# A change to a kernel

A Trainium2 kernel in raw Bass. Each change is traced through the code before it is run; then its result is given, and at the end why.

## The inputs

The reference program's inputs, by name, type and shape:

~~~text
x: float32 [8, 1, 224, 224]
L0_tok_W: float32 [256, 49]
L0_tok_b: float32 [256]
L0_tok_pos: float32 [1, 1024, 256]
L0_attn_w_qkv: float32 [768, 256]
L0_attn_b_qkv: float32 [768]
L0_attn_w_proj: float32 [256, 256]
L0_attn_b_proj: float32 [256]
L0_attn_scale: float32 []
L0_attn_riem_scale: float32 []
L0_attn_grassman_scale: float32 []
L0_attn_bn_gamma: float32 [24]
L0_attn_bn_beta: float32 [24]
L0_attn_bn_mean: float32 [24]
L0_attn_bn_var: float32 [24]
L0_attn_conv_w: float32 [8, 24]
L0_attn_conv_b: float32 [8]
L0_ffn_gamma: float32 [256]
L0_ffn_beta: float32 [256]
L0_ffn_Wr: float32 [256, 8]
L0_ffn_br: float32 [8]
L0_ffn_W1: float32 [8, 256, 512]
L0_ffn_b1: float32 [8, 512]
L0_ffn_W2: float32 [8, 512, 256]
L0_ffn_b2: float32 [8, 256]
~~~

## The kernel

This version passes the check below. Parts that the changes do not touch are left out, as marked.

~~~python
from contextlib import ExitStack
import concourse.bass as bass
from concourse import mybir
F32 = mybir.dt.float32
F16 = mybir.dt.float16
ALU = mybir.AluOpType
ACT = mybir.ActivationFunctionType
AX_X = mybir.AxisListType.X
ds = bass.ds
P = 128
B = 8
N = 1024
C = 256
H = 8
HD = C // H
NT = N // P
TILES = B * NT
CK = C // P
PD = 49
E = 8
F = 512
# ... lines 22 to 29 stand in the diff
    def __init__(self, sem, per=1, credit=0):
        self.sem, self.per, self.credit = sem, per, credit
    def start(self, eng):
        eng.sem_inc(self.sem, self.per * self.credit)
    def done(self, t):
        return (t + (1 + self.credit)) * self.per
    def freed(self, t, depth):
        assert depth <= self.credit
        return (t + (1 + self.credit - depth)) * self.per
class Maker:
    def __init__(self, nc, ctx, prefix):
        self.nc, self.ctx, self.prefix = nc, ctx, prefix
    def sb(self, name, shape, dt=F32):
        return self.ctx.enter_context(self.nc.sbuf_tensor(f"{self.prefix}_{name}", shape, dt))
    def ps(self, name, shape, dt=F32):
        return self.ctx.enter_context(self.nc.psum_tensor(f"{self.prefix}_{name}", shape, dt))
    def count(self, name, per=1, credit=0):
        return Count(self.ctx.enter_context(self.nc.semaphore(f"{self.prefix}_{name}")), per, credit)
def embed_and_project(nc, a, dr, hs):
    with ExitStack() as ctx:
# ... lines 50 to 81 left out
        weights = m.count("weights", 16 * 6)
# ... lines 83 to 111 left out
        block = ctx.enter_context(nc.Block())
# ... lines 113 to 119 left out
        def load_patches(eng, b, half):
            c = slice(half * N // 2, (half + 1) * N // 2)
            eng.dma_start(pat[:, c], a["pat"][b if isinstance(b, int) else ds(b, 1), :, c]).then_inc(pat_in[half].sem, 16)
        @block.sync
        def _(sp):
            load_patches(sp, 0, 0)
            load_patches(sp, 0, 1)
            sp.dma_start(tok_w[:], a["tok_w"]).then_inc(weights.sem, 16)
            sp.dma_start(pos_b[:], a["pos"]).then_inc(weights.sem, 16)
            sp.dma_start(tok_b[:], a["tok_b"]).then_inc(weights.sem, 16)
            sp.dma_start(w_qkv[:], a["w_qkv"]).then_inc(weights.sem, 16)
# ... lines 131 to 162 left out
        def _(pool):
            nc.gpsimd.memset(mhalf[:], -0.5).then_inc(half_ready.sem, 1)
            nc.gpsimd.memset(eps[:], EPS).then_inc(half_ready.sem, 1)
            pool.wait_ge(half_ready.sem, 2)
            with pool.Fori(0, TILES // 4) as quad:
                for t in range(4):
                    T = quad * 4 + t
                    pool.wait_ge(mv_done.sem, mv_done.done(T))
                    nc.gpsimd.tensor_tensor(veps[:, t:t + 1], mv[:, t, 1:2], eps[:], ALU.add).then_inc(ve_done.sem, 1)
                    pool.wait_ge(ve_done.sem, ve_done.done(T))
                    nc.gpsimd.tensor_tensor(rstd[:, t:t + 1], veps[:, t:t + 1], mhalf[:], ALU.pow).then_inc(rstd_done.sem, 1)
        @block.scalar
        def _(act):
# ... lines 176 to 189 left out
            def body(b, first, last):
                for t in range(NT):
                    if t in (0, 4) and not last:
                        act.wait_ge(tok_mm.sem, tok_mm.done(b * NT + t + 3))
                        load_patches(act, b + 1, t // 4)
                    if t < NT - 1 or not last:
                        z_t(*at(b, t + 1))
                    if t or not first:
                        qk_t(*at(b, t - 1))
                    if t == 0:
                        act.wait_ge(qk_done.sem, qk_done.done(b * NT))
                        act.wait_ge(top_store.sem, top_store.freed(b, 1))
                        nc.scalar.copy(top[:], qk[0:HD, 0, :]).then_inc(top_done.sem, 1)
# ... lines 203 to 206 left out
        def _(dve):
# ... lines 208 to 255 left out
            def body(b, first, last):
                for t in range(NT):
                    tail(*at(b, t))
                    if t < NT - 1 or not last:
                        z_low(*at(b, t + 1))
                    if t < NT - 2 or not last:
                        normed(*at(b, t + 2))
                    if t < NT - 3 or not last:
                        head(*at(b, t + 3))
                    if t or not first:
                        low_part(*at(b, t - 1))
# ... lines 267 to 275 left out
        def _(pe):
# ... lines 277 to 315 left out
            def body(b, first, last):
                for t in range(NT):
                    qkv(*at(b, t))
                    if t < NT - 1 or not last:
                        z_t(*at(b, t + 1))
                    if t or not first:
                        grams(*at(b, t - 1))
                    if t < NT - 4 or not last:
                        tokens(*at(b, t + 4))
# ... lines 325 to 330 left out
def orthonormal_operands(nc, a, dr):
    with ExitStack() as ctx:
# ... lines 333 to 349 left out
        rden = m.sb("rden", [P, HD])
# ... lines 351 to 357 left out
        ps = [m.ps(f"ps{k}", [P, 512]) for k in range(4)]
# ... lines 359 to 369 left out
        rden_done = m.count("rden_done")
        w_done = m.count("w_done")
        ot_done = m.count("ot_done")
# ... lines 373 to 379 left out
        rh_done = m.count("rh_done")
        rl_done = m.count("rl_done")
        mm = m.count("mm", credit=16)
# ... lines 383 to 385 left out
        block = ctx.enter_context(nc.Block())
        @block.sync
        def _(sp):
# ... lines 389 to 429 left out
        def _(pool):
# ... lines 431 to 455 left out
        def _(dve):
            lo_o.start(dve)
            dve.wait_ge(loaded.sem, loaded.done(0))
            for step in range(HD + LAG):
# ... lines 460 to 470 left out
                if n > 0:
                    dve.wait_ge(piv_done.sem, j + 1)
                    nc.vector.reciprocal(rpiv[:, j:j + 1], piv[:, j:j + 1]).then_inc(rpiv_done.sem, 1)
# ... lines 474 to 478 left out
                if n > 0:
                    dve.wait_ge(rpiv_done.sem, j + 1)
                    nc.vector.tensor_scalar(lcol[:, j, j + 1:HD], g[:, j, j + 1:HD], rpiv[:, j:j + 1], None,
                                            ALU.mult).then_inc(col_done.sem, 1)
                if i >= 0 and k > 0:
                    dve.wait_ge(rbeta_done.sem, i + 1)
                    nc.vector.scalar_tensor_tensor(den[:, i:i + 1], rbeta[:, i:i + 1], piv[:, i:i + 1], top[:, i, i:i + 1],
                                                   ALU.mult, ALU.subtract).then_inc(den_done.sem, 1)
                    nc.vector.scalar_tensor_tensor(w[:, 0:k], g[:, i, i + 1:HD], rbeta[:, i:i + 1], top[:, i, i + 1:HD],
                                                   ALU.mult, ALU.subtract).then_inc(w_done.sem, 1)
                if n > 0:
                    dve.wait_ge(col_done.sem, j + 1)
                    og = outer_g[:, 0:n * n].rearrange("p (i k) -> p i k", i=n)
                    nc.vector.tensor_tensor(og, lcol[:, j, j + 1:HD].unsqueeze(2).broadcast_to([P, n, n]),
                                            g[:, j:j + 1, j + 1:HD].broadcast_to([P, n, n]), ALU.mult).then_inc(og_done.sem, 1)
                if i >= 0 and k > 0:
                    dve.wait_ge(den_done.sem, i + 1)
                    nc.vector.reciprocal(rden[:, i:i + 1], den[:, i:i + 1]).then_inc(rden_done.sem, 1)
# ... lines 497 to 500 left out
                if i >= 0 and k > 0:
                    ot = outer_t[:, 0:k * k].rearrange("p (i k) -> p i k", i=k)
                    dve.wait_ge(rden_done.sem, i + 1)
                    dve.wait_ge(w_done.sem, i + 1)
                    nc.vector.scalar_tensor_tensor(ot, top[:, i + 1:HD, i:i + 1].broadcast_to([P, k, k]), rden[:, i:i + 1],
                                                   w[:, 0:k].unsqueeze(1).broadcast_to([P, k, k]), ALU.mult, ALU.mult
                                                   ).then_inc(ot_done.sem, 1)
                    dve.wait_ge(ot_done.sem, i + 1)
# ... lines 509 to 512 left out
            nc.vector.tensor_tensor(lt[:].rearrange("p k i -> p i k"), li[:], rbeta[:].unsqueeze(2).broadcast_to([P, HD, HD]),
                                    ALU.mult).then_inc(out_done.sem, 1)
            with dve.Fori(0, B // 2) as b2:
                for s in range(2):
                    b = b2 * 2 + s
                    dve.wait_ge(rt_in[s].sem, rt_in[s].done(b2))
                    dve.wait_ge(mm.sem, mm.done(8 * b - 1))
                    nc.vector.tensor_scalar(rt_hi[:], rt[:, s], GR, None, ALU.mult).then_inc(rh_done.sem, 1)
                    dve.wait_ge(rh_done.sem, rh_done.done(b))
                    nc.vector.scalar_tensor_tensor(rt_lo[:], rt[:, s], GR, rt_hi[:], ALU.mult, ALU.subtract
                                                   ).then_inc(rl_done.sem, 1)
# ... lines 524 to 531 left out
        def _(act):
            with act.Fori(0, B // 2) as b2:
                for s in range(2):
                    b = b2 * 2 + s
                    act.wait_ge(stores[s].sem, stores[s].freed(b2, 1))
                    for x in range(4):
                        for h in range(2):
                            act.wait_ge(mm.sem, mm.done(b * 8 + (2 * x + h)))
                            nc.scalar.copy(hi[:, s, x, h * 512:(h + 1) * 512], ps[(2 * x + h) % 4][:]).then_inc(hi_o.sem, 1)
        @block.tensor
        def _(pe):
            mm.start(pe)
            with pe.Fori(0, B // 2) as b2:
                for s in range(2):
                    b = b2 * 2 + s
                    pe.wait_ge(qt_in[s].sem, qt_in[s].done(b2))
                    pe.wait_ge(rl_done.sem, rl_done.done(b))
                    for x in range(4):
                        for h in range(2):
                            pe.wait_ge(lo_o.sem, lo_o.freed(b * 8 + (2 * x + h), 4))
                            c = slice(h * 512, (h + 1) * 512)
                            g = x % 2 * 2 + x // 2
                            for n, (r, part) in enumerate(((rt_hi, 0), (rt_hi, 1), (rt_lo, 0))):
                                last = pe.matmul(ps[(2 * x + h) % 4][:], r[:, g, :], qt[:, s, part, x, c], start=(n == 0), stop=(n == 2))
                            last.then_inc(mm.sem, 1)
def attention(nc, a, dr, hs):
    with ExitStack() as ctx:
        m = Maker(nc, ctx, "p3")
        NB = B * NT
        ident = m.sb("ident", [P, P])
        w_proj = m.sb("w_proj", [P, CK, C])
        b_proj = m.sb("b_proj", [P, 1, C])
        mix_w = m.sb("mix_w", [P, 3, H])
# ... lines 565 to 634 stand in the diff
            body(0, True, False)
            with eng.Fori(1, NB - 1) as blk:
                body(blk, False, False)
            body(NB - 1, False, True)
# ... lines 639 to 749 stand in the diff
                ins.then_inc(fold, 1)
                dve.wait_ge(fold, steps[0])
            dve.wait_ge(consts.sem, consts.done(0))
# ... lines 753 to 759 stand in the diff
            for n, w in ((2, 0), (3, 1)):
                link(nc.vector.tensor_tensor(cw[:, w], mix_w[:], coef[:, n].unsqueeze(2).broadcast_to([P, 3, H]), ALU.mult))
# ... lines 762 to 778 stand in the diff
            def shift(s, g):
                c = slice(g % 2, g % 2 + 1)
                dve.wait_ge(mx_done.sem, mx_done.done(2 * s + 1))
                nc.vector.tensor_scalar(mxc[:, c], mx[:, g % 2, 0:1], mx[:, g % 2, 1:2], const_x[:], ALU.max, ALU.add
# ... lines 783 to 927 stand in the diff
        NB = B * N // 512
        TB = 512 // P
        HT = F // P
        ident = m.sb("ident", [P, P])
        norm = m.sb("norm", [P, 2, CK])
        w_r = m.sb("w_r", [P, CK, E])
        b_r = m.sb("b_r", [P, E])
        b1 = m.sb("b1", [P, E, HT])
        b2 = m.sb("b2", [E, C])
        iota = m.sb("iota", [P, E])
        half = m.sb("half", [P, TB])
# ... lines 939 to 973 left out
        consts = m.count("consts", 16 * 7)
# ... lines 975 to 980 left out
        pool_set = m.count("pool_set")
# ... lines 982 to 1005 left out
        gh_done = m.count("gh_done", credit=4)
        gl_done = m.count("gl_done", credit=4)
# ... lines 1008 to 1011 left out
        block = ctx.enter_context(nc.Block())
        def blocks(eng, body):
            with eng.Fori(0, NB - 1) as blk:
                body(blk, False)
            body(NB - 1, True)
# ... lines 1017 to 1024 left out
        def _(sp):
# ... lines 1026 to 1032 left out
            def body(blk, last):
                if not last:
                    sp.wait_ge(acc_done.sem, acc_done.done(blk * YU + (TB - 1)))
                    sp.dma_start(hc[:], hs[:, ds(blk * TB + TB, TB), :]).then_inc(hc_in.sem, 16)
                sp.wait_ge(acc_done.sem, acc_done.done(blk * YU + (YU - 1)))
                sp.dma_start(out[ds(blk * TB, TB)].rearrange("t p c -> p t c"), o[:]).then_inc(stored.sem, 16)
# ... lines 1039 to 1041 left out
        def _(pool):
# ... lines 1043 to 1080 left out
        def _(act):
            gt_done.start(act)
            gh_done.start(act)
            def scaled(blk, c):
# ... lines 1085 to 1087 left out
                nc.scalar.activation(xf[:, c, :], ps_x[:], ACT.Identity, bias=norm[:, 1, c:c + 1],
                                     scale=norm[:, 0, c:c + 1]).then_inc(xf_done.sem, 1)
# ... lines 1090 to 1095 left out
            def high_part(blk):
                act.wait_ge(xf_done.sem, xf_done.done(2 * blk + 1))
                act.wait_ge(h_mm.sem, h_mm.freed(blk * (4 * E), 1))
                nc.scalar.copy(x_hi[:], xf[:]).then_inc(x_hi_done.sem, 1)
# ... lines 1100 to 1119 left out
            def body(blk, last):
                hidden(blk, 0)
                for e in range(E):
                    if e < E - 1:
                        hidden(blk, e + 1)
                    if not last and e in steps:
                        steps[e](blk + 1)
            blocks(act, body)
        @block.vector
        def _(dve):
# ... lines 1130 to 1158 left out
            def normalised(blk):
                hold(xt_mm, xt_mm.freed(2 * blk + 1, 2))
                centred(2 * blk + 1, z, xh, xh_done)
# ... lines 1162 to 1196 left out
            def low(blk, e):
# ... lines 1198 to 1226 left out
            def body(blk, last):
# ... lines 1228 to 1243 left out
        def _(pe):
# ... lines 1245 to 1269 left out
            def hidden(blk, e):
                if not isinstance(blk, int) or blk == 0:
                    wait_parts(pe, e)
                for t in range(HT):
                    u = blk * (4 * E) + (4 * e + t)
                    pe.wait_ge(gh_done.sem, gh_done.freed(u, 4))
# ... lines 1276 to 1282 left out
            def outputs(blk, e):
                for t in range(TB):
                    u = blk * YU + (4 * (e + 1) + t)
                    pe.wait_ge(acc_done.sem, acc_done.freed(u, 2))
# ... lines 1287 to 1290 left out
                    if t == 0:
                        pe.wait_ge(gl_done.sem, gl_done.done(blk * (4 * E) + (4 * e + 3)))
# ... lines 1293 to 1299 left out
            pe.wait_ge(consts.sem, consts.done(0))
            for k in sorted(steps):
                steps[k](0)
            def body(blk, last):
                pe.wait_ge(x_lo_done.sem, x_lo_done.done(blk))
                hidden(blk, 0)
                pe.wait_ge(gt_done.sem, gt_done.done(blk))
                outputs(blk, -1)
                for e in range(E):
                    if e < E - 1:
                        hidden(blk, e + 1)
                    outputs(blk, e)
                    if not last and e in steps:
                        steps[e](blk + 1)
            blocks(pe, body)
def program(nc, a, out):
    with ExitStack() as ctx:
# ... lines 1317 to 1325 left out
        dr = {
# ... lines 1327 to 1340 left out
def kernel(**inputs):
# ... lines 1342 to 1348 left out
    laid = {
        "pat": x,
        "tok_w": i["tok_W"].T,
        "pos": i["tok_pos"].reshape(NT, P, C).transpose(1, 0, 2),
        "tok_b": rows(i["tok_b"]),
        "w_qkv": i["attn_w_qkv"].T.reshape(CK, P, 3 * C).transpose(1, 0, 2),
        "b_qkv": rows(i["attn_b_qkv"]),
        "ident": np.eye(P, dtype=np.float32),
    }
    heads = [g * 4 + pr * 2 + hp for pr in range(2) for g in range(2) for hp in range(2)]
    kinds = lambda v: np.repeat(v.reshape(3, H)[:, heads].T, GS, axis=0)
    laid |= {
        "w_proj": i["attn_w_proj"].T.reshape(CK, P, C).transpose(1, 0, 2),
        "b_proj": rows(i["attn_b_proj"]).reshape(P, 1, C),
        "mix_w": np.repeat(i["attn_conv_w"].reshape(H, 3, H)[:, :, heads].transpose(2, 1, 0), GS, axis=0),
        "bn": np.stack([kinds(i["attn_bn_" + k]) for k in ("gamma", "beta", "mean", "var")]
# ... lines 1365 to 1370 stand in the diff
        "w_r": i["ffn_Wr"].reshape(CK, P, E).transpose(1, 0, 2),
        "b_r": rows(i["ffn_br"]),
        "b1": i["ffn_b1"].reshape(E, F // P, P).transpose(2, 0, 1),
        "b2": i["ffn_b2"],
        "iota": rows(np.arange(E, dtype=np.float32)),
        "w1": i["ffn_W1"].reshape(E, CK, P, F).transpose(2, 0, 1, 3).reshape(P, E, CK * F),
        "w2": i["ffn_W2"].reshape(E, F // P, P, C).transpose(2, 0, 1, 3).reshape(P, E, F // P * C),
    }
    nc = bacc.Bacc("TRN2", target_bir_lowering=False, num_devices=1)
    arrays, aps = {}, {}
    for name, v in laid.items():
        arrays[f"in_{name}"] = np.ascontiguousarray(v)
# ... lines 1383 to 1387 left out
~~~

## The check

Each version is built for the chip and then run in the instruction-level simulator with its race detector on. The run must end, and the outputs must be finite and agree with the reference within bounds. A version can fail by a data race, a semaphore race, a deadlock, NaN or inf, wrong values, a read of memory that it has not written, or a refusal by the build. The simulator fills memory that was never written with NaN and refuses most reads of bytes that still belong to an earlier tile. The race detector takes semaphore waits and drains, with what follows from them, as order. Queue order serves between TensorE's matmuls and transposes, except in the row-tile case below; on another engine it does not order a compute instruction's write after an earlier compute instruction's read, whatever the distance. It also counts as data races, when nothing orders them, two engines on one PSUM bank and 32-partition quadrant, reads included; two matmuls from different row tiles of one tiling mode into one bank and quadrant; and two Pool instructions in which different Q7 cores both read or both write the same 16 partitions, the cores being counted from each operand's start partition. A wait on an engine's compute instruction covers its earlier compute instructions. Most reads of SBUF or PSUM bytes last written under another tensor's name are refused, padding included.

## Change 1, to the kernel above

~~~diff
--- before.py
+++ after.py
@@ -22,8 +22,9 @@
 EPS = 1e-5
 WX = 64.0
 GR = 32.0
-MX = 16.0
+MX = 128.0
 DX = 1 / 8
+GX = 1 / 128
 GS = 16
 NG = P // GS
 class Count:
@@ -565,70 +566,73 @@
         bn = m.sb("bn", [P, 5, 3])
         mask = m.sb("mask", [P, GS])
         conv_b = m.sb("conv_b", [P, 1])
+        pick = m.sb("pick", [P, CK, P])
         half = m.sb("half", [P, 3])
         eps = m.sb("eps", [P, 3])
         ones = m.sb("ones", [P, 1])
-        one = m.sb("one", [P, 1], F16)
         coef = m.sb("coef", [P, 4, 3])
         cw = m.sb("cw", [P, 2, 3, H])
         mixer = m.sb("mixer", [P, 3, H, GS])
         shifter = m.sb("shifter", [P, 3, H, GS])
         const = m.sb("const", [P, 1])
+        const_x = m.sb("const_x", [P, 1])
+        mix_h = m.sb("mix_h", [P, 3, P], F16)
+        mix_l = m.sb("mix_l", [P, 3, P], F16)
         keys = m.sb("keys", [P, 2, 4, N], F16)
         v = m.sb("v", [P, NT, C])
-        q_in = m.sb("q_in", [P, 16, P], F16)
-        q_bd = m.sb("q_bd", [P, 16, NG, 2 * GS], F16)
-        mix_h = m.sb("mix_h", [P, 2, P], F16)
-        mix_l = m.sb("mix_l", [P, 2, P], F16)
-        const_x = m.sb("const_x", [P, 1])
-        s_h = m.sb("s_h", [P, 4, 2, 512], F16)
-        s_l = m.sb("s_l", [P, 4, 2, 512], F16)
-        s_dd = m.sb("s_dd", [P, 2, 512])
-        s_gg = m.sb("s_gg", [P, 4, 512])
+        q_bd = m.sb("q_bd", [P, 2, 16, 2, P // 2], F16)
+        s_h = m.sb("s_h", [P, 2, 3, 2, 512], F16)
+        s_l = m.sb("s_l", [P, 2, 3, 2, 512], F16)
+        dd = m.sb("dd", [P, 2, 512])
+        gg = m.sb("gg", [P, 2, 512])
         mx = m.sb("mx", [P, 2, 2])
         mxc = m.sb("mxc", [P, 2])
         bias = m.sb("bias", [P, 2])
         p = m.sb("p", [P, 2, N])
         pt = m.sb("pt", [P, NT, H, P])
-        sums = m.sb("sums", [P, 2, 2])
-        total = m.sb("total", [P, 2])
-        rden = m.sb("rden", [P, 2])
+        sums = m.sb("sums", [P, NG])
+        rden = m.sb("rden", [P, NG])
+        spread = m.sb("spread", [P, NG, GS])
+        rd = m.sb("rd", [P, CK, P])
         ot = m.sb("ot", [P, CK, P])
         delta = m.sb("delta", [P, 1, C])
         ps_d = m.ps("ps_d", [P, 2, 512])
-        ps_g = m.ps("ps_g", [P, 512])
+        ps_g = m.ps("ps_g", [P, 2, 512])
         ps_a = m.ps("ps_a", [P, 2, 512])
         ps_t = m.ps("ps_t", [P, NT, P])
-        ps_m = m.ps("ps_m", [P, 1, 512])
-        consts = m.count("consts", 16 * 7)
+        consts = m.count("consts", 16 * 8)
         set_up = m.count("set_up")
         pool_set = m.count("pool_set")
         fold = m.ctx.enter_context(nc.semaphore("p3_fold"))
         powed = m.count("powed")
-        k_in = {(kind, mh): m.count(f"k_in_{kind}{mh}", 64) for kind in range(2) for mh in range(2)}
+        shift_mm = m.count("shift_mm")
+        k_in = [m.count(f"k_in{kind}", 16 * 4) for kind in range(2)]
         v_in = m.count("v_in", 16)
-        qn_in = m.count("qn_in", 64)
-        qb_done = m.count("qb_done", credit=2)
-        d_mm = m.count("d_mm", credit=2 * NG)
-        g_mm = m.count("g_mm", credit=2 * NG)
-        mix_mm = m.count("mix_mm", credit=4)
-        tr_mm = m.count("tr_mm", credit=2)
-        pv_mm = m.count("pv_mm", credit=2)
+        q_in = [m.count(f"q_in{hf}", 16 * 4) for hf in range(2)]
+        d_mm = m.count("d_mm")
+        g_mm = m.count("g_mm")
+        mix_mm = m.count("mix_mm")
+        tr_mm = m.count("tr_mm")
+        pv_mm = m.count("pv_mm")
+        rd_mm = m.count("rd_mm")
         pj_mm = m.count("pj_mm")
-        dh_done = m.count("dh_done", 3)
-        dl_done = m.count("dl_done", credit=2)
-        gg_done = m.count("gg_done", credit=1)
-        dd_done = m.count("dd_done", credit=2)
+        dh_done = m.count("dh_done")
+        dd_done = m.count("dd_done")
+        gg_done = m.count("gg_done")
+        dl_done = m.count("dl_done")
+        rh_done = m.count("rh_done")
+        rl_done = m.count("rl_done")
+        gl_done = m.count("gl_done")
         mx_done = m.count("mx_done")
         mxc_done = m.count("mxc_done")
         bias_done = m.count("bias_done")
-        p_done = m.count("p_done", credit=2)
-        total_done = m.count("total_done")
-        pt_done = m.count("pt_done", credit=1)
+        p_done = m.count("p_done")
+        pt_done = m.count("pt_done")
         rden_done = m.count("rden_done")
-        pn_done = m.count("pn_done")
-        otc_done = m.count("otc_done")
-        delta_done = m.count("delta_done", credit=1)
+        spread_done = m.count("spread_done")
+        rd_done = m.count("rd_done")
+        ot_done = m.count("ot_done")
+        delta_done = m.count("delta_done")
         h_done = m.count("h_done")
         block = ctx.enter_context(nc.Block())
         def blocks(eng, body):
@@ -639,111 +643,110 @@
         @block.sync
         def _(sp):
             for tile, name in ((ident, "ident"), (w_proj, "w_proj"), (b_proj, "b_proj"), (mix_w, "mix_w"), (bn, "bn"),
-                               (mask, "mask"), (conv_b, "conv_b")):
+                               (mask, "mask"), (conv_b, "conv_b"), (pick, "pick")):
                 sp.dma_start(tile[:], a[name]).then_inc(consts.sem, 16)
-            def queries(b, nb, blk):
-                col = sp.snap(nb * P) if not isinstance(nb, int) else nb * P
-                if blk is not None:
-                    sp.wait_ge(qb_done.sem, qb_done.done(2 * blk - 1))
+            def queries(b, nb, hf):
+                col = sp.snap(nb * P + hf * 64) if not isinstance(nb, int) else nb * P + hf * 64
                 for hp in range(2):
                     for dup in range(2):
                         r = hp * 64 + dup * HD
-                        sp.dma_start(q_in[r:r + HD], dr["queries"][ds(b, 1), hp * HD:(hp + 1) * HD, :, ds(col, P)]
-                                     ).then_inc(qn_in.sem, 16)
-            with sp.Fori(0, B) as b:
-                sp.wait_ge(qb_done.sem, qb_done.done(2 * NT * b - 1))
-                queries(b, 0, None)
-                for mh in range(2):
-                    for kind, sem in ((0, d_mm), (1, g_mm)):
-                        sp.wait_ge(sem.sem, sem.done(b * (2 * NG * NT) - 2 + mh))
-                        for hp in range(2):
-                            for part in range(2):
-                                r = hp * 64 + part * HD
-                                sp.dma_start(keys[r:r + HD, kind, :, mh * 512:(mh + 1) * 512],
-                                             dr["keys"][ds(b, 1), hp * HD:(hp + 1) * HD, kind, part, :, mh * 512:(mh + 1) * 512]
-                                             ).then_inc(k_in[kind, mh].sem, 16)
+                        sp.dma_start(q_bd[r:r + HD, hf, :, hp, :],
+                                     dr["queries"][ds(b, 1), hp * HD:(hp + 1) * HD, :, ds(col, 64)]
+                                     ).then_inc(q_in[hf].sem, 16)
+            def keys_of(b):
+                for kind in range(2):
+                    for hp in range(2):
+                        for part in range(2):
+                            r = hp * 64 + part * HD
+                            sp.dma_start(keys[r:r + HD, kind], dr["keys"][ds(b, 1), hp * HD:(hp + 1) * HD, kind, part]
+                                         ).then_inc(k_in[kind].sem, 16)
+            sp.wait_ge(pool_set.sem, 5)
+            queries(0, 0, 0)
+            keys_of(0)
+            queries(0, 0, 1)
+            sp.dma_start(v[:], dr["v"][ds(0, 1)]).then_inc(v_in.sem, 16)
+            def refill(b, nb, blk):
+                sp.wait_ge(g_mm.sem, g_mm.done(blk * NG - 5))
+                queries(b, nb, 0)
+                sp.wait_ge(g_mm.sem, g_mm.done(blk * NG - 1))
+                queries(b, nb, 1)
+            with sp.Fori(1, NT) as nb:
+                refill(0, nb, nb)
+            with sp.Fori(1, B) as b:
+                sp.wait_ge(g_mm.sem, g_mm.done(b * (NG * NT) - 5))
+                queries(b, 0, 0)
+                sp.wait_ge(g_mm.sem, g_mm.done(b * (NG * NT) - 1))
+                keys_of(b)
+                queries(b, 0, 1)
                 sp.wait_ge(pv_mm.sem, pv_mm.done(b * NT - 1))
                 sp.dma_start(v[:], dr["v"][ds(b, 1)]).then_inc(v_in.sem, 16)
                 with sp.Fori(1, NT) as nb:
-                    queries(b, nb, b * NT + nb)
+                    refill(b, nb, b * NT + nb)
         @block.gpsimd
         def _(pool):
-            qb_done.start(pool)
             nc.gpsimd.memset(q_bd[:], 0.0).then_inc(pool_set.sem, 1)
             nc.gpsimd.memset(half[:], -0.5).then_inc(pool_set.sem, 1)
             nc.gpsimd.memset(eps[:], EPS).then_inc(pool_set.sem, 1)
             nc.gpsimd.memset(ones[:], 1.0).then_inc(pool_set.sem, 1)
-            nc.gpsimd.memset(one[:], 1.0).then_inc(pool_set.sem, 1)
+            nc.gpsimd.memset(sums[:], 0.0).then_inc(pool_set.sem, 1)
             pool.wait_ge(pool_set.sem, 5)
             pool.wait_ge(consts.sem, consts.done(0))
             nc.gpsimd.tensor_tensor(coef[:, 0], bn[:, 3], eps[:], ALU.add).then_inc(powed.sem, 1)
             pool.wait_ge(powed.sem, 1)
             nc.gpsimd.tensor_tensor(coef[:, 1], coef[:, 0], half[:], ALU.pow).then_inc(powed.sem, 1)
-            pool.wait_ge(powed.sem, 2)
-            with pool.Fori(0, NB) as blk:
-                for hf in range(2):
-                    pool.wait_ge(qn_in.sem, qn_in.done(blk))
-                    pool.wait_ge(g_mm.sem, g_mm.freed(blk * (2 * NG) + (8 * hf + 7), 2 * NG))
-                    for hp in range(2):
-                        r = slice(hp * 64, hp * 64 + 64)
-                        src = q_in[r, :, hf * 64:hf * 64 + 64].rearrange("p x (g n) -> p x g n", g=4)
-                        last = nc.gpsimd.tensor_tensor(q_bd[r, :, 4 * hf:4 * hf + 4, hp * GS:(hp + 1) * GS], src, one[r].unsqueeze(2).unsqueeze(3).broadcast_to([64, 16, 4, GS]), ALU.mult)
-                    last.then_inc(qb_done.sem, 1)
-        @block.scalar
-        def _(act):
-            gg_done.start(act)
-            p_done.start(act)
-            def high_part(u, k):
-                act.wait_ge(d_mm.sem, d_mm.done(u))
-                act.wait_ge(mix_mm.sem, mix_mm.freed(u, 4))
-                nc.scalar.copy(s_h[:, k, 0, :], ps_d[:, k % 2, :]).then_inc(dh_done.sem, 1)
-            def squares(u, k):
-                act.wait_ge(dd_done.sem, dd_done.freed(u, 2))
-                nc.scalar.activation(s_dd[:, k % 2, :], ps_d[:, k % 2, :], ACT.Square, scale=DX).then_inc(dh_done.sem, 1)
-                nc.scalar.activation(s_h[:, k, 1, :], ps_d[:, k % 2, :], ACT.Square, scale=DX).then_inc(dh_done.sem, 1)
-            def grass(u, k):
-                act.wait_ge(g_mm.sem, g_mm.done(u))
-                act.wait_ge(mix_mm.sem, mix_mm.freed(u, 4))
-                nc.scalar.activation(s_gg[:, k, :], ps_g[:], ACT.Square).then_inc(gg_done.sem, 1)
-            def weights(s, g, mh):
-                if mh == 0:
-                    act.wait_ge(bias_done.sem, bias_done.done(s))
-                    act.wait_ge(tr_mm.sem, tr_mm.freed(s, 2))
-                nc.scalar.activation(p[:, g % 2, mh * 512:(mh + 1) * 512], ps_a[:, mh, :], ACT.Exp,
-                                     scale=1 / MX, bias=bias[:, g % 2:g % 2 + 1], accum_out=sums[:, g % 2, mh:mh + 1]
-                                     ).then_inc(p_done.sem, 1)
+            def low_parts(s, k, second):
+                pool.wait_ge(rh_done.sem, rh_done.done(s))
+                if second:
+                    pool.wait_ge(mix_mm.sem, mix_mm.done(2 * s - 3))
+                nc.gpsimd.tensor_tensor(s_l[:, k, 1], dd[:], s_h[:, k, 1], ALU.subtract).then_inc(rl_done.sem, 1)
+                pool.wait_ge(gg_done.sem, gg_done.done(s))
+                nc.gpsimd.tensor_tensor(s_l[:, k, 2], gg[:], s_h[:, k, 2], ALU.subtract).then_inc(gl_done.sem, 1)
             def body(blk, first, last):
                 for g in range(NG):
                     s = blk * NG + g
-                    more = not (last and g == NG - 1)
-                    k = 2 * ((g + 1) % 2)
-                    if more:
-                        high_part(2 * s + 2, k)
-                        squares(2 * s + 2, k)
-                        grass(2 * s + 2, k)
-                        high_part(2 * s + 3, k + 1)
-                    weights(s, g, 0)
-                    weights(s, g, 1)
-                    if more:
-                        squares(2 * s + 3, k + 1)
-                        grass(2 * s + 3, k + 1)
-                    if g == 2 and not first:
-                        outputs_t(blk - 1)
-            def outputs_t(blk):
-                act.wait_ge(pv_mm.sem, pv_mm.done(blk))
-                nc.scalar.copy(ot[:].rearrange("p c n -> p (c n)"), ps_m[:, 0, 0:CK * P]).then_inc(otc_done.sem, 1)
-            for u in range(2):
-                high_part(u, u)
-                squares(u, u)
-                grass(u, u)
+                    if not (last and g == NG - 1):
+                        low_parts(s + 1, (g + 1) % 2, g or not first)
+            low_parts(0, 0, False)
+            blocks(pool, body)
+        @block.scalar
+        def _(act):
+            def features(s, k, start, second):
+                act.wait_ge(d_mm.sem, d_mm.done(s))
+                if not start:
+                    act.wait_ge(rl_done.sem, rl_done.done(s - 1))
+                nc.scalar.activation(dd[:], ps_d[:], ACT.Square, scale=DX).then_inc(dd_done.sem, 1)
+                if second:
+                    act.wait_ge(mix_mm.sem, mix_mm.done(2 * s - 3))
+                nc.scalar.copy(s_h[:, k, 0], ps_d[:]).then_inc(dh_done.sem, 1)
+                act.wait_ge(g_mm.sem, g_mm.done(s))
+                nc.scalar.activation(s_h[:, k, 2], ps_g[:], ACT.Square, scale=GX)
+                if not start:
+                    act.wait_ge(gl_done.sem, gl_done.done(s - 1))
+                nc.scalar.activation(gg[:], ps_g[:], ACT.Square, scale=GX).then_inc(gg_done.sem, 1)
+            def weights(s, g, second, spread_of):
+                act.wait_ge(bias_done.sem, bias_done.done(s))
+                if second:
+                    act.wait_ge(tr_mm.sem, tr_mm.done(s - 2))
+                if spread_of is not None:
+                    act.wait_ge(rden_done.sem, rden_done.done(spread_of))
+                nc.scalar.activation(p[:, g % 2].rearrange("p (h n) -> p h n", h=2), ps_a[:], ACT.Exp, scale=1 / MX,
+                                     bias=bias[:, g % 2:g % 2 + 1], accum_out=sums[:, g:g + 1]).then_inc(p_done.sem, 1)
+            def denominators(blk):
+                act.wait_ge(rd_mm.sem, rd_mm.done(blk))
+                nc.scalar.copy(rd[:], ps_t[:, 4:6]).then_inc(rd_done.sem, 1)
+            def body(blk, first, last):
+                for g in range(NG):
+                    s = blk * NG + g
+                    if not (last and g == NG - 1):
+                        features(s + 1, (g + 1) % 2, False, g or not first)
+                    if g == 1 and not first:
+                        denominators(blk - 1)
+                    weights(s, g, g > 1 or not first, blk - 1 if g == 0 and not first else None)
+            features(0, 0, True, False)
             blocks(act, body)
-            outputs_t(NB - 1)
+            denominators(NB - 1)
         @block.vector
         def _(dve):
-            pt_done.start(dve)
-            delta_done.start(dve)
-            dl_done.start(dve)
-            dd_done.start(dve)
             steps = [0]
             def link(ins):
                 steps[0] += 1
@@ -753,7 +756,7 @@
             dve.wait_ge(powed.sem, 2)
             link(nc.vector.tensor_tensor(coef[:, 0], bn[:, 0], coef[:, 1], ALU.mult))
             link(nc.vector.tensor_tensor(coef[:, 2], coef[:, 0], bn[:, 4], ALU.mult))
-            for kind, by in enumerate((MX, MX / DX ** 2, MX / GR ** 4)):
+            for kind, by in enumerate((MX, MX / DX ** 2, MX / (GR ** 4 * GX ** 2))):
                 link(nc.vector.tensor_scalar(coef[:, 2, kind:kind + 1], coef[:, 2, kind:kind + 1], by, None, ALU.mult))
             link(nc.vector.tensor_tensor(coef[:, 3], bn[:, 2], coef[:, 0], ALU.mult))
             link(nc.vector.tensor_tensor(coef[:, 3], bn[:, 1], coef[:, 3], ALU.subtract))
@@ -762,17 +765,20 @@
                 for kind in range(3):
                     link(nc.vector.tensor_tensor((mixer, shifter)[w][:, kind], cw[:, w, kind].unsqueeze(2).broadcast_to([P, H, GS]),
                                                  mask[:].unsqueeze(1).broadcast_to([P, H, GS]), ALU.mult))
-            link(nc.vector.tensor_copy(mix_h[:], mixer[:, 0:2].rearrange("p k o n -> p k (o n)")))
-            nc.vector.tensor_tensor(mix_l[:], mixer[:, 0:2].rearrange("p k o n -> p k (o n)"), mix_h[:], ALU.subtract
+            link(nc.vector.tensor_copy(mix_h[:], mixer[:].rearrange("p k o n -> p k (o n)")))
+            nc.vector.tensor_tensor(mix_l[:], mixer[:].rearrange("p k o n -> p k (o n)"), mix_h[:], ALU.subtract
                                     ).then_inc(set_up.sem, 1)
-            dve.wait_ge(pv_mm.sem, 2)
-            link(nc.vector.tensor_tensor(const[:], ps_m[:, 0, 0:1], conv_b[:], ALU.add))
+            dve.wait_ge(shift_mm.sem, 1)
+            link(nc.vector.tensor_tensor(const[:], ps_t[:, 0, 0:1], conv_b[:], ALU.add))
             link(nc.vector.tensor_scalar(const_x[:], const[:], MX, None, ALU.mult))
-            def low_dots(u, k):
-                dve.wait_ge(dh_done.sem, dh_done.done(u))
-                nc.vector.tensor_tensor(s_l[:, k, 0, :], ps_d[:, k % 2, :], s_h[:, k, 0, :], ALU.subtract).then_inc(dl_done.sem, 1)
-            def low_squares(k):
-                nc.vector.tensor_tensor(s_l[:, k, 1, :], s_dd[:, k % 2, :], s_h[:, k, 1, :], ALU.subtract).then_inc(dd_done.sem, 1)
+            def low_dots(s, k):
+                dve.wait_ge(dh_done.sem, dh_done.done(s))
+                nc.vector.tensor_tensor(s_l[:, k, 0], ps_d[:], s_h[:, k, 0], ALU.subtract).then_inc(dl_done.sem, 1)
+            def high_squares(s, k, second):
+                dve.wait_ge(dd_done.sem, dd_done.done(s))
+                if second:
+                    dve.wait_ge(mix_mm.sem, mix_mm.done(2 * s - 3))
+                nc.vector.tensor_copy(s_h[:, k, 1], dd[:]).then_inc(rh_done.sem, 1)
             def maximum(s, g, mh):
                 dve.wait_ge(mix_mm.sem, mix_mm.done(2 * s + mh))
                 nc.vector.tensor_reduce(mx[:, g % 2, mh:mh + 1], ps_a[:, mh, :], AX_X, ALU.max).then_inc(mx_done.sem, 1)
@@ -783,145 +789,147 @@
                                         ).then_inc(mxc_done.sem, 1)
                 dve.wait_ge(mxc_done.sem, mxc_done.done(s))
                 nc.vector.tensor_scalar(bias[:, c], mxc[:, c], -1 / MX, const[:], ALU.mult, ALU.add).then_inc(bias_done.sem, 1)
-            def normalised(s, g):
-                c = slice(g % 2, g % 2 + 1)
-                dve.wait_ge(p_done.sem, p_done.done(2 * s + 1))
-                nc.vector.tensor_tensor(total[:, c], sums[:, g % 2, 0:1], sums[:, g % 2, 1:2], ALU.add).then_inc(total_done.sem, 1)
-                dve.wait_ge(total_done.sem, total_done.done(s))
-                nc.vector.reciprocal(rden[:, c], total[:, c]).then_inc(rden_done.sem, 1)
-                dve.wait_ge(rden_done.sem, rden_done.done(s))
-                nc.vector.tensor_scalar(p[:, g % 2, :], p[:, g % 2, :], rden[:, c], None, ALU.mult).then_inc(pn_done.sem, 1)
-            def weights_t(s, g, blk, first):
+            def denominators(blk, s):
+                dve.wait_ge(p_done.sem, p_done.done(s - 1))
+                nc.vector.reciprocal(rden[:], sums[:]).then_inc(rden_done.sem, 1)
+                dve.wait_ge(rden_done.sem, rden_done.done(blk))
+                nc.vector.tensor_tensor(spread[:], rden[:].unsqueeze(2).broadcast_to([P, NG, GS]),
+                                        mask[:].unsqueeze(1).broadcast_to([P, NG, GS]), ALU.mult).then_inc(spread_done.sem, 1)
+            def weights_t(s, g, blk):
                 dve.wait_ge(tr_mm.sem, tr_mm.done(s))
-                if g == 0 and not first:
+                if blk is not None:
                     dve.wait_ge(pv_mm.sem, pv_mm.done(blk - 1))
                 nc.vector.tensor_copy(pt[:, :, :, g * GS:(g + 1) * GS], ps_t[:].rearrange("p t (o n) -> p t o n", o=H)
                                       ).then_inc(pt_done.sem, 1)
+            def outputs(blk):
+                dve.wait_ge(rd_done.sem, rd_done.done(blk))
+                nc.vector.tensor_tensor(ot[:].rearrange("p c (f n i) -> p (c f) i n", f=2, n=GS),
+                                        ps_t[:, 0:2].rearrange("p c (f i n) -> p (c f) i n", f=2, n=GS),
+                                        rd[:].rearrange("p c (f i n) -> p (c f) i n", f=2, n=GS), ALU.mult).then_inc(ot_done.sem, 1)
             def residual(blk):
                 dve.wait_ge(pj_mm.sem, pj_mm.done(blk))
-                nc.vector.tensor_tensor(delta[:], ps_m[:, :, 0:C], b_proj[:], ALU.add).then_inc(delta_done.sem, 1)
+                nc.vector.tensor_tensor(delta[:].rearrange("p a (c n) -> p (a c) n", c=CK), ps_t[:, 4:6],
+                                        b_proj[:].rearrange("p a (c n) -> p (a c) n", c=CK), ALU.add).then_inc(delta_done.sem, 1)
                 dve.wait_ge(delta_done.sem, delta_done.done(blk))
                 nc.vector.tensor_tensor(hs[:, ds(blk, 1), :], hs[:, ds(blk, 1), :], delta[:], ALU.add).then_inc(h_done.sem, 1)
             def body(blk, first, last):
                 for g in range(NG):
                     s = blk * NG + g
                     more = not (last and g == NG - 1)
-                    k = 2 * ((g + 1) % 2)
+                    if more:
+                        high_squares(s + 1, (g + 1) % 2, g or not first)
+                    if g == 1 and not first:
+                        outputs(blk - 1)
+                    if g == 2 and not first:
+                        residual(blk - 1)
                     maximum(s, g, 0)
-                    if g or not first:
-                        normalised(s - 1, (g - 1) % NG)
                     if more:
-                        low_dots(2 * s + 2, k)
+                        low_dots(s + 1, (g + 1) % 2)
+                    if g == 0 and not first:
+                        denominators(blk - 1, s)
                     maximum(s, g, 1)
                     shift(s, g)
-                    if more:
-                        low_squares(k)
                     if g or not first:
-                        weights_t(s - 1, (g - 1) % NG, blk, first)
-                    if more:
-                        low_dots(2 * s + 3, k + 1)
-                        low_squares(k + 1)
-                    if g == 4 and not first:
-                        residual(blk - 1)
-            for u in range(2):
-                low_dots(u, u)
-                low_squares(u)
+                        weights_t(s - 1, (g - 1) % NG, blk if g == 1 and not first else None)
+            high_squares(0, 0, False)
+            low_dots(0, 0)
             blocks(dve, body)
-            normalised(NB * NG - 1, NG - 1)
-            weights_t(NB * NG - 1, NG - 1, NB - 1, False)
+            denominators(NB - 1, NB * NG)
+            weights_t(NB * NG - 1, NG - 1, None)
+            outputs(NB - 1)
             residual(NB - 1)
             dve.wait_ge(h_done.sem, h_done.done(NB - 1))
         @block.tensor
         def _(pe):
-            d_mm.start(pe)
-            g_mm.start(pe)
-            mix_mm.start(pe)
-            tr_mm.start(pe)
-            pe.sem_inc(pv_mm.sem, 1)
             pe.wait_ge(pool_set.sem, 5)
             pe.wait_ge(set_up.sem, 1)
             for kind in range(3):
-                last_mm = pe.matmul(ps_m[:, 0, 0:1], shifter[:, kind].rearrange("p o n -> p (o n)"), ones[:], start=(kind == 0),
+                last_mm = pe.matmul(ps_t[:, 0, 0:1], shifter[:, kind].rearrange("p o n -> p (o n)"), ones[:], start=(kind == 0),
                                     stop=(kind == 2))
-            last_mm.then_inc(pv_mm.sem, 1)
-            def scores(blk, g, mh, kind):
-                u = 2 * (blk * NG + g) + mh
+            last_mm.then_inc(shift_mm.sem, 1)
+            def scores(blk, g, start):
+                s = blk * NG + g
                 if g % 4 == 0:
-                    pe.wait_ge(qb_done.sem, qb_done.done(2 * blk + g // 4))
-                if g == 0:
-                    pe.wait_ge(k_in[kind, mh].sem, k_in[kind, mh].done(blk // NT))
-                if kind:
-                    pe.wait_ge(gg_done.sem, gg_done.freed(u, 1))
-                else:
-                    pe.wait_ge(dl_done.sem, dl_done.freed(u, 2))
-                ps = ps_g[:] if kind else ps_d[:, mh, :]
-                for part in range(2):
-                    for pair in range(4):
-                        last_mm = pe.matmul(ps[pair * 32:(pair + 1) * 32], q_bd[:, kind * 8 + part * 4 + pair, g, :],
-                                            keys[:, kind, pair, mh * 512:(mh + 1) * 512], start=(part == 0),
-                                            stop=(part == 1))
-                last_mm.then_inc((g_mm if kind else d_mm).sem, 1)
-            def mixed(s, g, mh):
-                u = 2 * s + mh
-                k = 2 * (g % 2) + mh
-                pe.wait_ge(p_done.sem, p_done.freed(u, 2))
-                for kind, low in enumerate((dl_done, dd_done)):
-                    pe.wait_ge(low.sem, low.done(u))
-                    pe.matmul(ps_a[:, mh, :], mix_h[:, kind], s_h[:, k, kind, :], start=(kind == 0), stop=False)
-                    pe.matmul(ps_a[:, mh, :], mix_h[:, kind], s_l[:, k, kind, :], start=False, stop=False)
-                    pe.matmul(ps_a[:, mh, :], mix_l[:, kind], s_h[:, k, kind, :], start=False, stop=False)
-                pe.wait_ge(gg_done.sem, gg_done.done(u))
-                pe.matmul(ps_a[:, mh, :], mixer[:, 2].rearrange("p o n -> p (o n)"), s_gg[:, k, :], start=False, stop=True
-                          ).then_inc(mix_mm.sem, 1)
-            def transposed(s, g):
-                pe.wait_ge(pn_done.sem, pn_done.done(s))
-                pe.wait_ge(pt_done.sem, pt_done.freed(s, 1))
+                    pe.wait_ge(q_in[g // 4].sem, q_in[g // 4].done(blk))
+                for kind, (ps, mm) in enumerate(((ps_d, d_mm), (ps_g, g_mm))):
+                    if g == 0:
+                        pe.wait_ge(k_in[kind].sem, k_in[kind].done(blk // NT))
+                    if not start:
+                        if kind:
+                            pe.wait_ge(gg_done.sem, gg_done.done(s - 1))
+                        else:
+                            pe.wait_ge(dl_done.sem, dl_done.done(s - 1))
+                    for mh in range(2):
+                        for part in range(2):
+                            for pair in range(4):
+                                last_mm = pe.matmul(ps[pair * 32:(pair + 1) * 32, mh],
+                                                    q_bd[:, g // 4, kind * 8 + part * 4 + pair].rearrange("p h m -> p (h m)")[:, g % 4::4],
+                                                    keys[:, kind, pair, mh * 512:(mh + 1) * 512], start=(part == 0),
+                                                    stop=(part == 1))
+                    last_mm.then_inc(mm.sem, 1)
+            def mixed(s, k, mh, start):
+                if mh == 0 and not start:
+                    pe.wait_ge(p_done.sem, p_done.done(s - 1))
+                for kind, low in enumerate((dl_done, rl_done, gl_done)):
+                    if mh == 0:
+                        pe.wait_ge(low.sem, low.done(s))
+                    pe.matmul(ps_a[:, mh], mix_h[:, kind], s_h[:, k, kind, mh], start=(kind == 0), stop=False)
+                    pe.matmul(ps_a[:, mh], mix_l[:, kind], s_h[:, k, kind, mh], start=False, stop=False)
+                    last_mm = pe.matmul(ps_a[:, mh], mix_h[:, kind], s_l[:, k, kind, mh], start=False, stop=(kind == 2))
+                last_mm.then_inc(mix_mm.sem, 1)
+            def transposed(s, g, second, blk):
+                pe.wait_ge(p_done.sem, p_done.done(s))
+                if second:
+                    pe.wait_ge(pt_done.sem, pt_done.done(s - 1))
+                if blk is not None and g == 0:
+                    pe.wait_ge(ot_done.sem, ot_done.done(blk - 1))
+                if blk is not None and g == 1:
+                    pe.wait_ge(delta_done.sem, delta_done.done(blk - 1))
                 for t in range(NT):
                     last_mm = pe.transpose(ps_t[:, t, :], p[:, g % 2, t * P:(t + 1) * P], ident[:])
                 last_mm.then_inc(tr_mm.sem, 1)
             def weighted(blk):
                 pe.wait_ge(pt_done.sem, pt_done.done(blk * NG + NG - 1))
                 pe.wait_ge(v_in.sem, v_in.done(blk // NT))
-                pe.wait_ge(delta_done.sem, delta_done.freed(blk, 1))
                 for t in range(NT):
                     for c in range(CK):
                         for o in range(4 * c, 4 * c + 4):
                             r = o % 4 * HD
-                            last_mm = pe.matmul(ps_m[r:r + HD, 0, c * P:(c + 1) * P], v[:, t, o * HD:(o + 1) * HD], pt[:, t, o, :],
+                            last_mm = pe.matmul(ps_t[r:r + HD, c], v[:, t, o * HD:(o + 1) * HD], pt[:, t, o, :],
                                                 start=(t == 0 and c == 0), stop=(t == NT - 1), skip_group_check=True)
                 last_mm.then_inc(pv_mm.sem, 1)
-            def projected(blk):
-                pe.wait_ge(otc_done.sem, otc_done.done(blk))
+                pe.wait_ge(spread_done.sem, spread_done.done(blk))
                 for c in range(CK):
-                    last_mm = pe.matmul(ps_m[:, 0, 0:C], ot[:, c, :], w_proj[:, c, :], start=(c == 0), stop=(c == CK - 1))
+                    last_mm = pe.matmul(ps_t[:, 4 + c], pick[:, c], spread[:].rearrange("p g n -> p (g n)"), start=(c == 0),
+                                        stop=True, skip_group_check=True)
+                last_mm.then_inc(rd_mm.sem, 1)
+            def projected(blk, s):
+                pe.wait_ge(ot_done.sem, ot_done.done(blk))
+                if s is not None:
+                    pe.wait_ge(pt_done.sem, pt_done.done(s))
+                for c in range(CK):
+                    last_mm = pe.matmul(ps_t[:, 4:6], ot[:, c, :], w_proj[:, c, :], start=(c == 0), stop=(c == CK - 1))
                 last_mm.then_inc(pj_mm.sem, 1)
             def body(blk, first, last):
                 for g in range(NG):
                     s = blk * NG + g
-                    ahead = (blk, g + 1) if g < NG - 1 else (blk + 1, 0)
-                    more = not (last and g == NG - 1)
-                    mixed(s, g, 0)
+                    start = first and g == 0
+                    mixed(s, g % 2, 0, start)
+                    mixed(s, g % 2, 1, start)
+                    if not start:
+                        transposed(s - 1, (g - 1) % NG, g > 1 or not first, None if first else blk)
+                    if not (last and g >= NG - 2):
+                        scores(*((blk, g + 2) if g < NG - 2 else (blk + 1, g + 2 - NG)), False)
+                    if g == 0 and not first:
+                        weighted(blk - 1)
                     if g == 1 and not first:
-                        weighted(blk - 1)
-                    if more:
-                        scores(*ahead, 0, 0)
-                    mixed(s, g, 1)
-                    if more:
-                        scores(*ahead, 0, 1)
-                        scores(*ahead, 1, 0)
-                    if g or not first:
-                        transposed(s - 1, (g - 1) % NG)
-                    if more:
-                        scores(*ahead, 1, 1)
-                    if g == 3 and not first:
-                        projected(blk - 1)
-            for mh in range(2):
-                for kind in range(2):
-                    scores(0, 0, mh, kind)
+                        projected(blk - 1, s - 1)
+            scores(0, 0, True)
+            scores(0, 1, False)
             blocks(pe, body)
-            transposed(NB * NG - 1, NG - 1)
+            transposed(NB * NG - 1, NG - 1, True, None)
             weighted(NB - 1)
-            projected(NB - 1)
+            projected(NB - 1, None)
 def experts(nc, a, hs, out):
     with ExitStack() as ctx:
         m = Maker(nc, ctx, "p4")
@@ -1365,6 +1373,7 @@
                        + [rows(np.stack([i["attn_scale"], i["attn_riem_scale"], i["attn_grassman_scale"]]))], axis=1),
         "mask": np.tile(np.eye(GS, dtype=np.float32), (H, 1)),
         "conv_b": np.repeat(i["attn_conv_b"], GS).reshape(P, 1),
+        "pick": np.repeat(np.eye(H, dtype=np.float32).repeat(GS, axis=0), HD, axis=1).reshape(P, CK, P),
     }
     laid |= {
         "norm": np.stack([i["ffn_gamma"].reshape(CK, P).T, i["ffn_beta"].reshape(CK, P).T], axis=1),
~~~

### Trace

**Step 1, the diff in order.**
- Constants: `MX` goes from 16 to 128, and `GX = 1/128` is new.
- Buffers: `q_in` and `one` go. `pick`, `spread`, `rd` and `dd`/`gg` arrive. `s_h`/`s_l` become `[P,2,3,2,512]` F16, `q_bd` becomes `[P,2,16,2,64]`, `sums` is `[P,NG]`.
- PSUM: `ps_g` has two banks and `ps_m` is gone. `ps_t` (two banks) also holds the outputs, the spread denominators and the projection.
- Semaphores: nearly all credits are 0. `shift_mm`, `rd_mm`, `rh_done`, `rl_done`, `gl_done`, `spread_done` and `rd_done` are new.
- SP writes queries straight into `q_bd`. Pool makes two low parts. ACT makes squares and exp. DVE applies denominators after the weighted sum. PE scores two groups ahead.
- Host: `pick` is added.

**Step 2, space and constants.** PSUM is 2+2+2+2 = 8 banks. SBUF growth is +8192 (`s_h`, `s_l`), -4096 (queries), -4096 (`gg`) and about 3 KiB of small tiles, so a sum is unneeded. Eight constant DMAs meet `consts` = 16*8. DVE waits for them and PE waits for `set_up`, which covers `pick`, `ident` and `w_proj`.

**Step 3, `q_bd`.** Do the zero blocks survive, and who orders the DMA? The memset increments `pool_set`; SP and PE both wait for 5. The DMA writes rows of `hp` only into block `hp`, so the other block stays zero. Refill of half 0 waits `done(blk*NG - 5)`: for blk 1, `g_mm` >= 4, so groups 0 to 3 are scored. Half 1 waits for 8. PE waits `q_in[hf].done(blk)` = 64(blk+1), and the next fill follows a `g_mm` increment made after that wait, so no increments mix. Keys of batch 1 wait for `g_mm` >= 64; `v` waits for `pv_mm` >= 8. PE needs `q_in[0].done(8)` at g=6 of block 7. SP issues it after `g_mm` >= 60, reached at g=1 of that block. The `v` wait is met at g=0 of block 8, before the next refill is needed. No cycle.

**Step 4, query order.** The stationary slice `[:, g % 4::4]` takes 32 of 128 columns: per head 16 queries 4i + g%4, an interleaved choice where the old one was contiguous. Is it undone? `ot` is addressed `(f n i)`, so f*64+4n+i, from `ps_t` `(f i n)` at f*64+16i+n with g = 4f+i. They match, and `rd` has the same order.

**Step 5, feature chain.** `ps_d`: PE writes group s; ACT squares then copies (`dh_done`); DVE waits `dh_done.done(s)` and reads; PE's next write waits `dl_done.done(s-1)`. ACT and DVE never read its banks together. `ps_g` is read by ACT alone, and PE waits `gg_done`. `dd` is rewritten after `rl_done.done(s-1)`; Pool incremented that after `rh_done`, so DVE's read is covered too. `gg` waits `gl_done.done(s-1)`. The ACT write of `s_h[:, k, 2]` has no increment, but `gg_done` on the later ACT instruction covers it.

Slots k = s%2: reuse at s=2 needs mix of s=0 finished, `mix_mm.done(2*2-3)` = 2, met by its second half. ACT, DVE and Pool all wait for it. `low_dots` does not, but `high_squares(s)` ahead of it on DVE did. `second` is false only for s=0 and 1.

**Step 6, `ps_a`, exp and sums.** `mixed(s, k, 0)` waits `p_done.done(s-1)`, after ACT's read of both banks. DVE reads bank 0 while PE writes bank 1, which are different banks. `bias` follows both maxima. Exp writes `p[g%2]` after `tr_mm.done(s-2)`. `sums[:, 0]` is rewritten at g=0 only after `rden_done.done(blk-1)`, and columns 1 to 7 come later on ACT. Pool's zeroing of `sums` precedes by way of PE's `pool_set` wait.

**Step 7, `ps_t` in a middle block, blk=1.** Bank A is t 0..3, bank B is t 4..7.
- g=0, s=8: PE transposes s=7 after `pt_done.done(6)`. `weighted(0)` waits `pt_done.done(7)`, then writes bank A; after `spread_done` it writes `ps_t[:, 4 + c]` in bank B.
- ACT reads bank B after `rd_mm`. DVE reads bank A after `rd_done.done(0)`.
- g=1: PE transposes s=8 after `ot_done.done(0)`, which follows `rd_done`, so both readers are finished. `projected(0, 8)` waits `pt_done.done(8)`, then overwrites bank B.
- g=2: DVE's residual waits `pj_mm`; PE's next transpose waits `delta_done.done(0)`.

No unordered sharing of a bank is found. At the start, DVE's read of `ps_t[:, 0, 0:1]` precedes bias, exp and so the first transpose.

**Step 8, written bits.** In `weighted`, the c=0, t=0 matmuls start in each quadrant and clear bank A there; c=1 finds clear bits and overwrites. The `pick` matmul with c=0 clears bank B, and c=1 overwrites. In `projected` the start covers all 256 columns. This is the zero-region rule that the Trainium skill's PSUM page states.

**Step 9, deadlock.** At g=1 of blk 1, DVE needs `dd_done(10)`; group 10 was scored at g=0. Then `outputs(0)` needs `rd_mm`, issued at g=0 once DVE has made `spread_done` and `pt_done(7)`, both in its g=0. ACT's g=0 exp needs `rden_done(0)`, made before `bias_done(8)`. PE's `scores` for s=11 need `dl_done(10)`, issued after `outputs(0)` and mix 9's first half. All are ahead. The tail matches: scores stop at g=5 of the last block, `transposed`, `weighted` and `projected` meet DVE's and ACT's last calls.

**Step 10, same-engine and small buffers.** Could DVE overwrite `delta`, `rden` or `mxc` after its own unordered read? DVE waits for its own `mxc_done` in every group, which covers all earlier DVE instructions. `rd` and `spread` are freed through `ot_done` and `rd_done`; `ot` through `pj_mm`; `pt` through `pv_mm.done(blk-1)` at g=1.

**Step 11, values.** The third kind stores GR^4*GX^2 = 64 times the square; its coefficient is MX/64 = 2, consistent. `mix_h` for kind 1 carries 8192 times the coefficient, below F16 limits unless that factor reaches about 8; the inputs are not printed. Denominator: `pick[p, j]` is 1 where p//16 = j//32, and `mask` picks n, so `rd[m, c, 16g+n]` is the reciprocal for head 4c+m//32, matching `r = o % 4 * HD`. Unnormalised p is at most about 1, so sums stay finite.

**Step 12, operands.** `outputs` and `residual` take one PSUM input each. Pool touches SBUF only, from partition 0. `projected` writes a `[P,2,128]` output from a 256-column operand, 256 elements in one bank; whether the builder wants equal shapes is not printed.

**Step 13, weighing.** No fault is established. Left over are the output's shape in `projected` and the F16 range of the mixer. The riskiest new access is the shared `ps_t`; the transpose of group 0 over the outputs and denominators is closed by `pe.wait_ge(ot_done.sem, ot_done.done(blk - 1))`. The forecast is a pass.

Verdict before the run: it passes the check (chance of passing: 83 in 100).

### Result

The version passed the check. It also gave the right result on a Trainium2 chip.

## Why change 1 passed

A near version failed with a data race:

~~~text
RaceCondition: Single-core race (core 0)
READ(p3_gg) without proper synchronization with prior op WRITE(p3_gg) which is Activation instruction #226, but this READ is only synchronized with Activation instructions through #225.
Prior Instruction I-4130 : ACT Activation out=[dt.float32@p3_gg_set:[[1024, 128], [1, 1024]]] in=[dt.float32@p3_ps_g_set:[[1024, 128], [1, 1024]], 0, 0.0078125, 0] func=ActivationFunctionType.Square  update:S[p3_gg_done]++1
[cut]
~~~

From that version to this one:

~~~diff
--- before.py
+++ after.py
@@ -620,5 +620,4 @@
         dd_done = m.count("dd_done")
         gg_done = m.count("gg_done")
-        gh_done = m.count("gh_done")
         dl_done = m.count("dl_done")
         rh_done = m.count("rh_done")
@@ -701,5 +700,5 @@
                     pool.wait_ge(mix_mm.sem, mix_mm.done(2 * s - 3))
                 nc.gpsimd.tensor_tensor(s_l[:, k, 1], dd[:], s_h[:, k, 1], ALU.subtract).then_inc(rl_done.sem, 1)
-                pool.wait_ge(gh_done.sem, gh_done.done(s))
+                pool.wait_ge(gg_done.sem, gg_done.done(s))
                 nc.gpsimd.tensor_tensor(s_l[:, k, 2], gg[:], s_h[:, k, 2], ALU.subtract).then_inc(gl_done.sem, 1)
             def body(blk, first, last):
@@ -721,5 +720,5 @@
                 nc.scalar.copy(s_h[:, k, 0], ps_d[:]).then_inc(dh_done.sem, 1)
                 act.wait_ge(g_mm.sem, g_mm.done(s))
-                nc.scalar.activation(s_h[:, k, 2], ps_g[:], ACT.Square, scale=GX).then_inc(gh_done.sem, 1)
+                nc.scalar.activation(s_h[:, k, 2], ps_g[:], ACT.Square, scale=GX)
                 if not start:
                     act.wait_ge(gl_done.sem, gl_done.done(s - 1))
~~~

The easiest place to break is Pool's second low part, which reads both `gg` and `s_h[:, k, 2]`. ACT writes `s_h[:, k, 2]` first and `gg` second. Here only the second write increments, `gg_done`, and Pool waits on it with `pool.wait_ge(gg_done.sem, gg_done.done(s))` before the subtraction. By the rule the check states, a wait on an engine's compute instruction covers its earlier compute instructions, so this one wait orders both writes, the one without an increment included.

The near version gave the first write its own `gh_done` and made Pool wait on that. Such a wait covers earlier compute instructions, never later ones, so the write of `gg` was left open. The message says so: the read of `p3_gg` is synchronized with Activation only through #225, while the write is #226, a Square with scale 0.0078125 (`GX`) that updates `p3_gg_done`. That #225 is the `s_h[:, k, 2]` write is likely from the adjacent numbers; the message does not name it.

The reverse direction is held by `act.wait_ge(gl_done.sem, gl_done.done(s - 1))` before ACT rewrites `gg`. The other new sharing, `ps_t`, is held by the waits on `ot_done`, `pt_done` and `delta_done` before PE overwrites it.

The trace in hindsight. The forecast was right. Step 5 decided it: "`gg_done` on the later ACT instruction covers it" is the one-way cover on which the near version's fault turns. The step closed the `s_h[:, k, 2]` half and the rewrite of `gg`, but never quoted Pool's wait before the read of `gg`. The recounted values hold: `g_mm` at 4, 8, 60 and 64, `mix_mm` at 2, eight PSUM banks, 64 for GR^4*GX^2, and 8192 for the second kind. Two doubts were left on unprinted matter, the `[P,2,128]` output in `projected` and the F16 range of the mixer. The build accepted the first, and the test inputs stayed within bounds on the second.

To carry over. When one reader takes two buffers written by consecutive instructions of another engine, check that its wait counts the later write; a semaphore on the earlier one leaves the later buffer unordered.
